# A change to a kernel

A Trainium2 kernel in raw Bass for eight cores. Each change is traced through the code before it is run; then its result is given, and at the end why.

## The inputs

From the reference program:

~~~python
kernel_name = 'mk_recurrent_d1_jaxref_r4_e6d03b'
_drawn_inputs = setup_inputs
def setup_inputs(seed: int=0):
    np.random.seed(seed)
    _w = jnp.asarray
    def _L0_attn_setup():
        import jax, jax.numpy as jnp
        import numpy as np
        B, S, D = (8, 512, 256)
        key = jax.random.key(seed)
        k1, k2, k3, k4 = jax.random.split(key, 4)
        x = jax.random.normal(k1, (B, S, D), dtype=jnp.float32)
        W0 = jax.random.normal(k2, (D, D), dtype=jnp.float32) / jnp.sqrt(jnp.float32(D))
        Wkv = jax.random.normal(k3, (2 * D, D), dtype=jnp.float32) / jnp.sqrt(jnp.float32(D))
        bkv = jax.random.normal(k4, (2 * D,), dtype=jnp.float32) * 0.01
        eta = jnp.float32(0.1)
        return {'x': x, 'W0': W0, 'Wkv': Wkv, 'bkv': bkv, 'eta': eta}
    _L0_attn_in = _L0_attn_setup()
    def _L0_ffn_setup():
        import jax, jax.numpy as jnp
        import numpy as np
        HIDDEN = 256
        NUM_EXPERTS = 16
        TOP_K = 6
        EPS = 1e-10
        key = jax.random.key(seed)
        k1, k2, k3, k4 = jax.random.split(key, 4)
        tokens = jax.random.normal(k1, (4, 512, HIDDEN), dtype=jnp.float32)
        bound = 1.0 / np.sqrt(HIDDEN)
        router_w = jax.random.uniform(k2, (NUM_EXPERTS, HIDDEN), jnp.float32, -bound, bound)
        router_b = jax.random.uniform(k3, (NUM_EXPERTS,), jnp.float32, -bound, bound)
        expert_w = jax.random.normal(k4, (NUM_EXPERTS, HIDDEN, HIDDEN), dtype=jnp.float32) / np.sqrt(HIDDEN)
        return {'tokens': tokens, 'router_w': router_w, 'router_b': router_b, 'expert_w': expert_w}
    _L0_ffn_in = _L0_ffn_setup()
    _d = {'L0_attn_x': _L0_attn_in['x'], 'L0_attn_W0': _L0_attn_in['W0'], 'L0_attn_Wkv': _L0_attn_in['Wkv'], 'L0_attn_bkv': _L0_attn_in['bkv'], 'L0_attn_eta': _L0_attn_in['eta'], 'L0_ffn_router_w': _L0_ffn_in['router_w'], 'L0_ffn_router_b': _L0_ffn_in['router_b'], 'L0_ffn_expert_w': _L0_ffn_in['expert_w']}
    _x0 = _d['L0_attn_x']
    _d['L0_attn_x'] = jax.random.normal(jax.random.fold_in(jax.random.key(seed), 1), (8, 1024, 256), dtype=_x0.dtype)
    del _x0
    return _d
def setup_inputs(seed=0):
    import zlib
    import numpy as np
    out = dict(_drawn_inputs(seed))
    spreads = {}
    factors = {'L0_attn_bkv': 200.0}
    for name, (base, spread) in spreads.items():
        noise = np.random.default_rng([zlib.crc32(name.encode()), seed]).standard_normal(out[name].shape)
        drawn = base * np.exp(spread * noise) if base else spread * noise
        out[name] = jnp.asarray(drawn.astype(out[name].dtype))
    for name, factor in factors.items():
        out[name] = (out[name] * factor).astype(out[name].dtype)
    return out
~~~

## The kernel

This version passes the check below. Parts that the changes do not touch are left out, as marked.

~~~python
import concourse.bass as bass
from concourse import mybir
from contextlib import ExitStack
FP32 = mybir.dt.float32
FP16 = mybir.dt.float16
INT32 = mybir.dt.int32
ALU = mybir.AluOpType
ACT = mybir.ActivationFunctionType
AX = mybir.AxisListType
P = 128
CORES = 8
BATCH, STEPS, D = 8, 1024, 256
COLS = D // CORES
CHUNKS = STEPS * BATCH // P
CHUNK_STEPS = P // BATCH
HALVES = D // P
EXPERTS, TOP_K = 16, 6
VR = COLS + EXPERTS
LN_EPS, EPS = 1e-5, 1e-10
X_SCALE = 256.0
W_TOP = 16384.0
EXPONENT = 0x7F800000
MAGIC = 0x5F3759DF
LOWEST = -3.4028234663852886e38
GROUP = 4
PAIRS = 48
GROUP_SPANS = [(n, n + GROUP) for n in range(0, PAIRS, GROUP)] + [(n, n + 2) for n in range(PAIRS, CHUNKS, 2)]
GROUPS = len(GROUP_SPANS)
GROUP_OF = [g for g, (a, b) in enumerate(GROUP_SPANS) for _ in range(a, b)]
GROUP_END = [b - 1 for _, b in GROUP_SPANS]
NORM_GROUPS = [(0, 2), (2, 8)] + [(n, n + 8) for n in range(8, CHUNKS, 8)]
NEWTON_STEPS = 3
EARLY_OPS = 3 * NEWTON_STEPS
EARLY_NORMS = 2
NORM_GROUP_OF = [n for n, (a, b) in enumerate(NORM_GROUPS) for _ in range(a, b)]
NORM, TURN, GRAM, SQUARE, PROD4 = 5, 4, 3, 2, 1
EXPERT_ITER = [j + (j < CHUNKS - 1) for j in range(CHUNKS)]
MARKED, CHOSEN, GATES = 1, 2, 3
GATE_ITER = [max(GROUP_END[GROUP_OF[j]] + GATES, j + (GROUP + GATES - 1 if j < PAIRS - GROUP else
                                                      GATES + 2 if j < PAIRS else GATES + 1))
             for j in range(CHUNKS)]
DIRECT = CHUNKS - 2
SUM_ITER = [GATE_ITER[j] + (j < DIRECT) for j in range(CHUNKS)]
SILU_ITER = [SUM_ITER[j] + 1 for j in GROUP_END]
BESIDE = [CHUNKS - 5, CHUNKS - 3]
LAST_ITER = CHUNKS - 1
STATS_ITER = [0 if j < 14 else 1 if j < 16 else j // GROUP * GROUP - 14 + j % GROUP // 2 for j in range(CHUNKS)]
X_RING = 8
Z_RING = 10
S_RING = 6
G_RING = 3
E_BANKS = 2
N2T = P - 16
FULL_M = 72
def program(nc, x_in, state_in, expert_in, bias_in, out):
    ctx = ExitStack()
    with ctx:
        def sb(name, shape, dt=FP32):
            return ctx.enter_context(nc.sbuf_tensor(name, shape, dt))
        def pb(name, shape):
            return ctx.enter_context(nc.psum_tensor(name, shape, FP32))
        def sem(name):
            return ctx.enter_context(nc.semaphore(name))
# ... lines 64 to 72 left out
        neg_g = sb("neg_g", [P, 1])
        ident = sb("ident", [P, P])
# ... lines 75 to 97 left out
        xs = sb("xs", [P, X_RING, D])
# ... lines 99 to 103 left out
        m4 = sb("m4", [P, 2, P])
        prod4 = sb("prod4", [P, 2, 64])
        prod8 = sb("prod8", [P, 2, 32])
        s0 = sb("s0", [P, S_RING, P])
        rvl = sb("rvl", [P, CHUNKS, COLS + VR + 2])
        err = sb("err", [P, CHUNKS, COLS])
        top = sb("top", [P, CHUNKS, 8])
        shift_l = sb("shift_l", [P, G_RING, GROUP, EXPERTS])
        ex = sb("ex", [P, G_RING, GROUP, EXPERTS])
        rest = sb("rest", [P, G_RING, GROUP, EXPERTS + 2])
        sel = sb("sel", [P, G_RING, GROUP, EXPERTS])
        sel_u = sb("sel_u", [P, G_RING, GROUP, EXPERTS])
        ex_sum = sb("ex_sum", [P, G_RING, GROUP])
# ... lines 117 to 133 left out
        sg = sb("sg", [P, G_RING, GROUP, COLS])
        result = z_sum
        t_bank = pb("t_bank", [P, HALVES, D])
        gram_bank = pb("gram_bank", [P, 512])
        power_bank = pb("power_bank", [P, 512])
        factor_bank = pb("factor_bank", [P, 512])
        eighth_bank = pb("eighth_bank", [P, 512])
        chain_bank = pb("chain_bank", [P, 512])
        e_bank = [pb(f"e_bank{n}", [P, EXPERTS, COLS]) for n in range(E_BANKS)]
        t_ps = t_bank[:, :, 0:P]
        gram_ps = gram_bank[:, 0:P]
        sq_w, p4_w, p4s_w = P - 16, P - 32, P - 16
        n2_ps, m2_ps = power_bank[0:sq_w, 0:sq_w], power_bank[:, P:P + sq_w]
        p4_ps = power_bank[:, 2 * P:2 * P + p4_w]
        p4s_ps, prod4_ps = factor_bank[:, 0:p4s_w], factor_bank[:, p4s_w:p4s_w + 96]
        eighth_ps, prod12_ps = eighth_bank[0:FULL_M, 0:64], eighth_bank[0:FULL_M, 32:64]
        prod8_ps = eighth_bank[0:64, 0:64]
        mem_ps, err_ps = chain_bank[:, 0:COLS + VR], chain_bank[:, P:P + COLS]
        grad_ps = chain_bank[:, 2 * P:2 * P + HALVES * COLS]
        norm_ps = e_bank[E_BANKS - 1][:, 0, 0:EXPERTS]
        x_parts = NORM_GROUPS
        x_loaded = [sem(f"x_loaded{n}") for n in range(len(x_parts))]
        w_loaded = sem("w_loaded")
        small_loaded = sem("small_loaded")
        stored = sem("stored")
# ... lines 159 to 162 left out
        masks_scaled = sem("masks_scaled")
# ... lines 164 to 181 left out
        turned = sem("turned")
# ... lines 183 to 186 left out
        m1_ready = sem("m1_ready")
# ... lines 188 to 197 left out
        s4_ready = sem("s4_ready")
        prod8_done = sem("prod8_done")
        eighths_ready = sem("eighths_ready")
        prod12_done = sem("prod12_done")
        s0_ready = sem("s0_ready")
        mem_done = sem("mem_done")
        resid_ready = sem("resid_ready")
        err_done = sem("err_done")
        err_ready = sem("err_ready")
        grad_done = sem("grad_done")
        state_ready = sem("state_ready")
        experts_done = sem("experts_done")
        experts_ready = sem("experts_ready")
        gated = sem("gated")
        gated_beside = sem("gated_beside")
        paired = sem("paired")
# ... lines 214 to 229 left out
        state = state_vr[:, :, 0:COLS]
        resid, value = rvl[:, :, 0:COLS], rvl[:, :, COLS:2 * COLS]
        logit, marked_logit = rvl[:, :, 2 * COLS:COLS + VR], rvl[:, :, 2 * COLS:]
        ROUTE, GUESS, NEWTON = 9, 5, 4 * NEWTON_STEPS
        def of(g):
            return slice(*GROUP_SPANS[g])
        def size(g):
            return GROUP_SPANS[g][1] - GROUP_SPANS[g][0]
        def end(g):
            return GROUP_SPANS[g][1]
        def chunk(j):
            return 0 <= j < CHUNKS
        G56, G58, G60, G62 = range(GROUPS - 4, GROUPS)
        def gated_by_vector(j):
            return j + 1 - sum(n <= j for n in BESIDE)
        def experts_at(k):
            return [j for j in range(CHUNKS) if EXPERT_ITER[j] == k]
        def group_after(k, lag):
            return [g for g in range(GROUPS) if GROUP_END[g] + lag == k]
# ... lines 249 to 280 left out
            def scaled_weights(h):
                pool.wait_ge(scale_step, 7)
                wide = w_scale[:].unsqueeze(2).broadcast_to([P, EXPERTS, COLS])
                nc.gpsimd.tensor_tensor(w_sq[:, h], w_raw[:, h], wide, ALU.mult).then_inc(w_scaled, 1)
            def low_weights(h):
                pool.wait_ge(w_scaled, h + 1)
                pool.wait_ge(w_high, h + 1)
                nc.gpsimd.tensor_tensor(w_lo[:, h], w_sq[:, h], w_hi[:, h], ALU.subtract).then_inc(w_low, 1)
# ... lines 289 to 308 left out
            def low_part(j):
                pool.wait_ge(xt_ready, 2 * (j + 1))
                r = j % X_RING
                nc.gpsimd.tensor_tensor(xt_lo[:, r].rearrange("p h t -> p (h t)"), xt[:, r].rearrange("p h t -> p (h t)"),
                                        xt_hi[:, r].rearrange("p h t -> p (h t)"), ALU.subtract).then_inc(lo_ready, 1)
            def first_factor(j):
                pool.wait_ge(m1_ready, j + 1)
                if j >= S_RING:
                    pool.wait_ge(err_done, j - S_RING + 1)
                nc.gpsimd.affine_select(out=s0[:, j % S_RING, :], in_=m1[:, j % 2, 1, :], compare_op=ALU.not_equal,
                                        fill=1.0, base=0, pattern=[[-1, P]],
                                        channel_multiplier=1).then_inc(first_ready, 1)
            def gate_beside(j):
                pool.wait_ge(experts_ready, j + 1)
                pool.wait_ge(gate_ready, GROUP_OF[j] + 1)
                pool.wait_ge(paired, j - 2)
                nc.gpsimd.tensor_tensor(prod[:, j % 3], z_raw[:, j % Z_RING],
                                        gate[:, j, :].unsqueeze(2).broadcast_to([P, EXPERTS, COLS]),
                                        ALU.mult).then_inc(gated_beside, 1)
# ... lines 328 to 339 left out
            def shift_logits(g):
                pool.wait_ge(top_ready, end(g))
                if g >= G_RING:
                    pool.wait_ge(ex_ready, g - G_RING + 1)
                nc.gpsimd.tensor_tensor(shift_l[:, g % G_RING, 0:size(g)], logit[:, of(g), :],
                                        top[:, of(g), 0:1].broadcast_to([P, size(g), EXPERTS]),
                                        ALU.subtract).then_inc(shifted_l, 1)
            def unscaled_choice(g):
                pool.wait_ge(route[g % G_RING], ROUTE * (g // G_RING) + 1)
                if g >= G_RING:
                    pool.wait_ge(gate_ready, g - G_RING + 1)
                nc.gpsimd.tensor_tensor(sel_u[:, g % G_RING, 0:size(g)], sel[:, g % G_RING, 0:size(g)],
                                        unscale[:].unsqueeze(1).broadcast_to([P, size(g), EXPERTS]),
                                        ALU.mult).then_inc(sel_scaled, 1)
            def before_silu(g):
                pool.wait_ge(summed, end(g))
                pool.wait_ge(eps_ready, g + 1)
                if g >= G_RING:
                    pool.wait_ge(silu_ready, g - G_RING + 1)
                nc.gpsimd.tensor_tensor(z[:, g % G_RING, 0:size(g)], z_sum[:, of(g), :],
                                        eps_term[:, of(g)].unsqueeze(2).broadcast_to([P, size(g), COLS]),
                                        ALU.add).then_inc(z_ready, 1)
            def readout(g):
                pool.wait_ge(err_ready, end(g))
                if g >= G_RING:
                    pool.wait_ge(sg_ready, g - G_RING + 1)
                nc.gpsimd.tensor_tensor(y[:, g % G_RING, 0:size(g)], err[:, of(g), :], value[:, of(g), :],
                                        ALU.add).then_inc(y_ready, 1)
            def output(g):
                pool.wait_ge(sg_ready, g + 1)
                nc.gpsimd.tensor_tensor(result[:, of(g), :], sg[:, g % G_RING, 0:size(g)], x_all[:, of(g), 0:COLS],
                                        ALU.add).then_inc(out_ready, 1)
# ... lines 372 to 426 left out
        def _(act):
# ... lines 428 to 430 left out
            def weight_squares():
                act.wait_ge(w_loaded, 16)
                nc.scalar.activation(w_sq[:].rearrange("p h e c -> p (h e c)"),
                                     w_raw[:].rearrange("p h e c -> p (h e c)"), ACT.Square).then_inc(w_squared, 1)
            def normalize(j):
                act.wait_ge(shift_ready, NORM_GROUP_OF[j] + 1)
                if NORM_GROUP_OF[j] < EARLY_NORMS:
                    act.wait_ge(early_rstd, NORM_GROUP_OF[j] + 1)
                if j >= X_RING:
                    act.wait_ge(grad_done, j - X_RING + 1)
                nc.scalar.activation(xs[:, j % X_RING, :], x_all[:, j, :], ACT.Identity, bias=shift[:, j:j + 1],
                                     scale=rstd[:, j:j + 1]).then_inc(xn_ready, 1)
            def experts_out(j):
                act.wait_ge(experts_done, j + 1)
                if j >= Z_RING:
                    act.wait_ge(gated, j - Z_RING + 1)
                nc.scalar.activation(z_raw[:, j % Z_RING], e_bank[j % E_BANKS][:], ACT.Copy).then_inc(experts_ready, 1)
            def turned_out(j):
                act.wait_ge(turned, j + 1)
                r = j % X_RING
                if j >= X_RING:
                    act.wait_ge(experts_done, j - X_RING + 1)
                    act.wait_ge(mem_done, j - X_RING + 1)
                nc.scalar.activation(xt_hi[:, r], t_ps, ACT.Copy).then_inc(xt_ready, 1)
                nc.scalar.activation(xt[:, r], t_ps, ACT.Copy).then_inc(xt_ready, 1)
            def squares_out(j):
                act.wait_ge(sq_done, j + 1)
                if j >= 2:
                    act.wait_ge(p4_done, j - 1)
                nc.scalar.activation(m2[0:sq_w, j % 2, P:P + sq_w], n2_ps, ACT.Copy).then_inc(n2_ready, 1)
            def turned_squares_out(j):
                act.wait_ge(sq_turned, j + 1)
                nc.scalar.activation(m2[:, j % 2, 0:sq_w], m2_ps, ACT.Copy).then_inc(m2_ready, 1)
            def fourths_out(j):
                act.wait_ge(p4_done, j + 1)
                if j >= 2:
                    act.wait_ge(prod12_done, j - 1)
                nc.scalar.activation(m4[:, j % 2, 0:p4_w], p4_ps, ACT.Copy).then_inc(m4_ready, 1)
            def product4_out(j):
                act.wait_ge(prod4_done, j + 1)
                if j >= 2:
                    act.wait_ge(prod8_done, j - 1)
                nc.scalar.activation(prod4[0:96, j % 2, :], prod4_ps[0:96, 32:96], ACT.Copy).then_inc(prod4_kept, 1)
            def eighths_out(j):
                act.wait_ge(prod8_done, j + 1)
                if j >= 2:
                    act.wait_ge(prod12_done, j - 1)
                nc.scalar.activation(prod8[0:64, j % 2, :], prod8_ps[:, 32:64], ACT.Copy).then_inc(eighths_ready, 1)
            def error_out(j):
                act.wait_ge(err_done, j + 1)
                nc.scalar.activation(err[:, j, :], err_ps, ACT.Copy).then_inc(err_ready, 1)
            def exponent(g):
                act.wait_ge(shifted_l, g + 1)
                if g >= G_RING:
                    act.wait_ge(route[g % G_RING], ROUTE * (g // G_RING - 1) + 3)
                nc.scalar.activation(ex[:, g % G_RING, 0:size(g)], shift_l[:, g % G_RING, 0:size(g)], ACT.Exp).then_inc(ex_ready, 1)
            def tanh(g):
                if g < G62:
                    act.wait_ge(z_ready, g + 1)
                else:
                    act.wait_ge(last_z_ready, 1)
                if g >= G_RING:
                    act.wait_ge(silu_ready, g - G_RING + 1)
                nc.scalar.activation(th[:, g % G_RING, 0:size(g)], z[:, g % G_RING, 0:size(g)], ACT.Tanh, scale=0.5).then_inc(th_ready, 1)
            weight_squares()
            normalize(0)
            normalize(1)
            turned_out(0)
            turned_out(1)
            act.wait_ge(zeros_ready, 5)
            squares_out(0)
            turned_squares_out(0)
# ... lines 503 to 506 left out
            normalize(2)
            eighths_out(0)
            fourths_out(1)
            turned_out(2)
            normalize(3)
            product4_out(1)
            error_out(0)
            eighths_out(1)
            turned_out(3)
            squares_out(2)
            turned_squares_out(2)
            normalize(4)
            normalize(5)
            fourths_out(2)
            turned_out(4)
            for k in range(1, LAST_ITER):
                if chunk(k + TURN):
                    turned_out(k + TURN)
                if chunk(k + PROD4):
                    product4_out(k + PROD4)
                if chunk(k):
                    error_out(k)
                if chunk(k + SQUARE):
                    squares_out(k + SQUARE)
                if chunk(k + NORM):
                    normalize(k + NORM)
                if chunk(k + SQUARE):
                    turned_squares_out(k + SQUARE)
                if chunk(k + PROD4):
                    eighths_out(k + PROD4)
                for g in group_after(k, MARKED):
                    exponent(g)
                for j in experts_at(k):
                    experts_out(j)
                if chunk(k + SQUARE):
                    fourths_out(k + SQUARE)
                for g in range(GROUPS):
                    if SILU_ITER[g] == k:
                        tanh(g)
            error_out(CHUNKS - 1)
            exponent(G62)
# ... lines 548 to 553 left out
        def _(dve):
            steps = [0]
            def link(ins):
                steps[0] += 1
                ins.then_inc(setup_step, 1)
                dve.wait_ge(setup_step, steps[0])
            def scaled_masks():
                dve.wait_ge(small_loaded, 32)
                link(nc.vector.tensor_scalar(neg_g[:], bias_eta[:, VR:], -2.0 / (BATCH * D * X_SCALE * X_SCALE), None,
                                             ALU.mult))
                dve.wait_ge(masks_ready, 2)
                nc.vector.tensor_scalar(masks[:], masks[:], neg_g[:], None, ALU.mult).then_inc(masks_scaled, 1)
            def first_state():
                w0, w_value = state_raw[:, :, 0:COLS], state_raw[:, :, COLS:2 * COLS]
                nc.vector.tensor_scalar(state_vr[:, :, COLS:], state_raw[:, :, COLS:], 1.0 / X_SCALE, None,
                                        ALU.mult).then_inc(vr_ready, 1)
                link(nc.vector.tensor_tensor(w0, w0, w_value, ALU.subtract))
                nc.vector.tensor_scalar(state, w0, 1.0 / X_SCALE, None, ALU.mult).then_inc(state_ready, 1)
                nc.vector.tensor_scalar(signed_bias[:, 0:COLS], bias_eta[:, 0:COLS], -1.0, None,
                                        ALU.mult).then_inc(bias_ready, 1)
                nc.vector.tensor_copy(signed_bias[:, COLS:], bias_eta[:, 0:VR]).then_inc(bias_ready, 1)
# ... lines 575 to 589 left out
            def scaled_deviations(n):
                c = slice(*NORM_GROUPS[n])
                dve.wait_ge(early_newton, EARLY_OPS * (n + 1))
                nc.vector.tensor_scalar(rstd[:, c], unscaled_rstd[:, c], X_SCALE, None, ALU.mult).then_inc(early_rstd, 1)
                nc.vector.scalar_tensor_tensor(out=shift[:, c], in0=neg_mean[:, c], scalar=X_SCALE,
                                               in1=unscaled_rstd[:, c], op0=ALU.mult,
                                               op1=ALU.mult).then_inc(shift_ready, 1)
            def weight_norms():
                dve.wait_ge(w_squared, 1)
                nc.vector.tensor_reduce(sq_part[:], w_sq[:].rearrange("p h e c -> p e h c"), AX.XY,
                                        ALU.add).then_inc(sq_ready, 1)
# ... lines 601 to 621 left out
            def high_weights(h):
                dve.wait_ge(scale_step, 7)
                wide = w_scale[:].unsqueeze(2).broadcast_to([P, EXPERTS, COLS])
                nc.vector.tensor_tensor(w_hi[:, h], w_raw[:, h], wide, ALU.mult).then_inc(w_high, 1)
            def statistics(j):
                dve.wait_ge(x_loaded[[a <= j < b for a, b in x_parts].index(True)], 16)
                if j >= 8:
                    dve.wait_ge(mv_ready, j - 7)
                nc.vector.bn_stats(stats[:, j % 8, :], x_all[:, j, :]).then_inc(stats_ready, 1)
            def mean_and_variance(j):
                dve.wait_ge(stats_ready, j + 1)
                nc.vector.bn_aggr(mv[:, j, :], stats[:, j % 8, :]).then_inc(mv_ready, 1)
            def guesses(n):
                c, base = slice(*NORM_GROUPS[n]), GUESS * n
                dve.wait_ge(mv_ready, NORM_GROUPS[n][1])
                nc.vector.tensor_scalar(vare[:, c], mv[:, c, 1], LN_EPS, None, ALU.add).then_inc(guess_step, 1)
                nc.vector.tensor_scalar(neg_half_v[:, c], mv[:, c, 1], LN_EPS, -0.5, ALU.add,
                                        ALU.mult).then_inc(guess_step, 1)
                nc.vector.tensor_scalar(neg_mean[:, c], mv[:, c, 0], -1.0, None, ALU.mult).then_inc(guess_step, 1)
                dve.wait_ge(guess_step, base + 1)
                nc.vector.tensor_scalar(half_bits[:, c], vare[:, c].bitcast(INT32), 1, None,
                                        ALU.logical_shift_right).then_inc(guess_step, 1)
                dve.wait_ge(guess_step, base + 4)
                nc.vector.tensor_scalar(root[0][:, c].bitcast(INT32), half_bits[:, c], -1.0, float(MAGIC), ALU.mult,
                                        ALU.add).then_inc(guess_step, 1)
            def masked_gram(j):
                dve.wait_ge(gram_done, j + 1)
                if j == 0:
                    dve.wait_ge(masks_scaled, 1)
                if j >= 2:
                    dve.wait_ge(sq_done, j - 1)
                    dve.wait_ge(first_ready, j - 1)
                nc.vector.tensor_tensor(m1[:, j % 2], gram_ps.unsqueeze(1).broadcast_to([P, 2, P]), masks[:],
                                        ALU.mult).then_inc(m1_ready, 1)
            def top_logits(j):
                dve.wait_ge(resid_ready, j + 1)
                nc.vector.max(top[:, j, :], logit[:, j, :]).then_inc(top_ready, 1)
            def second_factor(j):
                dve.wait_ge(p4_done, j + 1)
                r = j % S_RING
                nc.vector.tensor_tensor(s0[0:112, r, 16:P], s0[0:112, r, 16:P], p4s_ps[0:112, :],
                                        ALU.add).then_inc(s2_ready, 1)
            def third_factor(j):
                dve.wait_ge(prod4_kept, j + 1)
                r = j % S_RING
                nc.vector.tensor_tensor(s0[0:96, r, 32:P], s0[0:96, r, 32:P], prod4_ps[0:96, :],
                                        ALU.add).then_inc(s4_ready, 1)
            def fourth_factor(j):
                dve.wait_ge(prod12_done, j + 1)
                r = j % S_RING
                nc.vector.tensor_tensor(s0[0:64, r, 64:P], s0[0:64, r, 64:P], prod8_ps,
                                        ALU.add).then_inc(s0_ready, 1)
            def residual(j):
                dve.wait_ge(mem_done, j + 1)
                if j == 0:
                    dve.wait_ge(bias_ready, 2)
                nc.vector.tensor_tensor(rvl[:, j, 0:COLS + VR], mem_ps, signed_bias[:], ALU.add).then_inc(resid_ready, 1)
            def update(j):
                dve.wait_ge(grad_done, j + 1)
                dve.wait_ge(state_ready, j + 1)
                nc.vector.scalar_tensor_tensor(out=state, in0=grad_ps.rearrange("p (h c) -> p h c", h=HALVES),
                                               scalar=neg_g[:], in1=state, op0=ALU.mult,
                                               op1=ALU.add).then_inc(state_ready, 1)
            def gate_experts(j):
                dve.wait_ge(experts_ready, j + 1)
                dve.wait_ge(gate_ready, GROUP_OF[j] + 1)
                if 3 <= j < DIRECT + 3:
                    dve.wait_ge(paired, j - 2)
                if j >= DIRECT + 3:
                    dve.wait_ge(summed, j - 2)
                nc.vector.tensor_tensor(prod[:, j % 3], z_raw[:, j % Z_RING],
                                        gate[:, j, :].unsqueeze(2).broadcast_to([P, EXPERTS, COLS]),
                                        ALU.mult).then_inc(gated, 1)
            def sum_experts(j):
                if j < DIRECT:
                    dve.wait_ge(paired, j + 1)
                    terms = pair[:, j % 3]
                else:
                    dve.wait_ge(gated, gated_by_vector(j))
                    terms = prod[:, j % 3]
                nc.vector.tensor_reduce(z_sum[:, j, :], terms.rearrange("p e c -> p c e"), AX.X,
                                        ALU.add).then_inc(summed, 1)
            def mark(g):
                dve.wait_ge(top_ready, end(g))
                nc.vector.memset(top[:, of(g), TOP_K:8], LOWEST).then_inc(marked, 1)
            def replace(j):
                g = GROUP_OF[j]
                dve.wait_ge(marked, g + 1)
                if g >= G_RING:
                    dve.wait_ge(route[g % G_RING], ROUTE * (g // G_RING - 1) + 1)
                nc.vector.match_replace(rest[:, g % G_RING, j - GROUP_SPANS[g][0], :], top[:, j, :], marked_logit[:, j, :],
                                        LOWEST).then_inc(replaced, 1)
            def choose(g):
                r, n = g % G_RING, size(g)
                dve.wait_ge(replaced, end(g))
                dve.wait_ge(ex_ready, g + 1)
                if g >= G_RING:
                    dve.wait_ge(sel_scaled, g - G_RING + 1)
                nc.vector.scalar_tensor_tensor(out=sel[:, r, 0:n], in0=rest[:, r, 0:n, 0:EXPERTS], scalar=LOWEST,
                                               in1=ex[:, r, 0:n], op0=ALU.is_equal, op1=ALU.mult).then_inc(route[g % G_RING], 1)
            def both_sums(g):
                r, n = g % G_RING, size(g)
                dve.wait_ge(route[g % G_RING], ROUTE * (g // G_RING) + 1)
                nc.vector.tensor_reduce(sel_sum[:, r, 0:n], sel[:, r, 0:n], AX.X, ALU.add).then_inc(route[g % G_RING], 1)
                nc.vector.tensor_reduce(ex_sum[:, r, 0:n], ex[:, r, 0:n], AX.X, ALU.add).then_inc(route[g % G_RING], 1)
            def denominator(g):
                r, n = g % G_RING, size(g)
                dve.wait_ge(route[g % G_RING], ROUTE * (g // G_RING) + 3)
                nc.vector.scalar_tensor_tensor(out=denom[:, r, 0:n], in0=ex_sum[:, r, 0:n], scalar=EPS,
                                               in1=sel_sum[:, r, 0:n], op0=ALU.mult, op1=ALU.add).then_inc(route[g % G_RING], 1)
            def one_over_denominator(g):
                r, n = g % G_RING, size(g)
                dve.wait_ge(route[g % G_RING], ROUTE * (g // G_RING) + 4)
                nc.vector.reciprocal(rdenom[:, r, 0:n], denom[:, r, 0:n]).then_inc(route[g % G_RING], 1)
            def weights_total(g):
                r, n = g % G_RING, size(g)
                dve.wait_ge(route[g % G_RING], ROUTE * (g // G_RING) + 5)
                nc.vector.tensor_tensor(total[:, r, 0:n], sel_sum[:, r, 0:n], rdenom[:, r, 0:n],
                                        ALU.mult).then_inc(route[g % G_RING], 1)
            def guarded_total(g):
                r, n = g % G_RING, size(g)
                dve.wait_ge(route[g % G_RING], ROUTE * (g // G_RING) + 6)
                nc.vector.tensor_scalar(acc[:, r, 0:n], total[:, r, 0:n], EPS, None, ALU.max).then_inc(route[g % G_RING], 1)
                nc.vector.tensor_scalar(eps_term[:, of(g)], total[:, r, 0:n], EPS, None,
                                        ALU.mult).then_inc(eps_ready, 1)
            def one_over_total(g):
                r, n = g % G_RING, size(g)
                dve.wait_ge(route[g % G_RING], ROUTE * (g // G_RING) + 7)
                nc.vector.reciprocal(racc[:, r, 0:n], acc[:, r, 0:n]).then_inc(route[g % G_RING], 1)
            def gate_factor(g):
                r, n = g % G_RING, size(g)
                dve.wait_ge(route[g % G_RING], ROUTE * (g // G_RING) + 8)
                nc.vector.tensor_tensor(factor[:, r, 0:n], rdenom[:, r, 0:n], racc[:, r, 0:n],
                                        ALU.mult).then_inc(route[g % G_RING], 1)
            def gates(g):
                r, n = g % G_RING, size(g)
                dve.wait_ge(route[g % G_RING], ROUTE * (g // G_RING) + 9)
                dve.wait_ge(sel_scaled, g + 1)
                nc.vector.tensor_tensor(gate[:, of(g), :], sel_u[:, r, 0:n],
                                        factor[:, r, 0:n].unsqueeze(2).broadcast_to([P, n, EXPERTS]),
                                        ALU.mult).then_inc(gate_ready, 1)
            def silu(g):
                r, n = g % G_RING, size(g)
                dve.wait_ge(th_ready, g + 1)
                if g >= G_RING:
                    dve.wait_ge(sg_ready, g - G_RING + 1)
                nc.vector.scalar_tensor_tensor(out=silu2[:, r, 0:n], in0=th[:, r, 0:n], scalar=1.0, in1=z[:, r, 0:n],
                                               op0=ALU.add, op1=ALU.mult).then_inc(silu_ready, 1)
            def sum_before_silu(g):
                dve.wait_ge(summed, end(g))
                dve.wait_ge(eps_ready, g + 1)
                dve.wait_ge(silu_ready, g - G_RING + 1)
                nc.vector.tensor_tensor(z[:, g % G_RING, 0:size(g)], z_sum[:, of(g), :],
                                        eps_term[:, of(g)].unsqueeze(2).broadcast_to([P, size(g), COLS]),
                                        ALU.add).then_inc(last_z_ready, 1)
            def product(g):
                r, n = g % G_RING, size(g)
                dve.wait_ge(silu_ready, g + 1)
                dve.wait_ge(y_ready, g + 1)
                if g >= G_RING:
                    dve.wait_ge(out_ready, g - G_RING + 1)
                nc.vector.scalar_tensor_tensor(out=sg[:, r, 0:n], in0=silu2[:, r, 0:n], scalar=0.5, in1=y[:, r, 0:n],
                                               op0=ALU.mult, op1=ALU.mult).then_inc(sg_ready, 1)
# ... lines 785 to 813 left out
            high_weights(0)
            fourth_factor(0)
            second_factor(1)
            residual(0)
            high_weights(1)
            third_factor(1)
            statistics(8)
            masked_gram(2)
            top_logits(0)
            for j in range(9, 12):
                statistics(j)
            for j in range(8, 12):
                mean_and_variance(j)
            update(0)
            for j in range(12, 14):
                statistics(j)
                mean_and_variance(j)
            for k in range(1, LAST_ITER):
                routed, finished = group_after(k, CHOSEN), [g for g in range(GROUPS) if SILU_ITER[g] + 1 == k]
                fresh = [j for j in range(CHUNKS) if STATS_ITER[j] == k]
                if chunk(k + SQUARE):
                    masked_gram(k + SQUARE)
                if chunk(k - 1 + SQUARE):
                    second_factor(k - 1 + SQUARE)
                if chunk(k - 1 + PROD4):
                    fourth_factor(k - 1 + PROD4)
                residual(k)
                for g in group_after(k, MARKED):
                    mark(g)
                for g in routed:
                    choose(g)
                for j in range(CHUNKS):
# ... lines 846 to 865 left out
                    weights_total(g)
                for j in fresh:
                    if j + 1 == NORM_GROUPS[NORM_GROUP_OF[j]][1]:
                        guesses(NORM_GROUP_OF[j])
                for g in routed:
                    guarded_total(g)
                if not routed:
                    update(k)
                for g in group_after(k, MARKED):
                    for j in range(*GROUP_SPANS[g]):
                        replace(j)
                for g in routed:
                    one_over_total(g)
                if routed:
                    update(k)
                for g in routed:
                    gate_factor(g)
                for j in range(CHUNKS):
                    if SUM_ITER[j] == k:
                        sum_experts(j)
                for g in routed:
                    gates(g)
            choose(G60)
            sum_experts(CHUNKS - 6)
            both_sums(G60)
            fourth_factor(CHUNKS - 1)
            denominator(G60)
            residual(CHUNKS - 1)
            one_over_denominator(G60)
            weights_total(G60)
            top_logits(CHUNKS - 1)
            guarded_total(G60)
# ... lines 898 to 930 left out
        def _(pe):
            def transposes(j):
                pe.wait_ge(xn_ready, j + 1)
                if j >= 1:
                    pe.wait_ge(xt_ready, 2 * j)
                for h in range(HALVES):
                    last = nc.tensor.transpose(t_bank[:, h, 0:P], xs[:, j % X_RING, h * P:(h + 1) * P], ident[:])
                last.then_inc(turned, 1)
            def keep_warm(n):
                for _ in range(n):
                    nc.tensor.matmul(e_bank[0][:, 0:4, :], ident[:], ident[:], start=True, stop=True)
            def norms():
                pe.wait_ge(zeros_ready, 5)
                pe.wait_ge(sq_ready, 1)
                nc.tensor.matmul(norm_ps, ones[:], sq_part[:], start=True, stop=True).then_inc(norm_done, 1)
            def gram(j):
                pe.wait_ge(xt_ready, 2 * (j + 1))
                pe.wait_ge(lo_ready, j + 1)
                if j >= 1:
                    pe.wait_ge(m1_ready, j)
                hi, lo = xt_hi[:, j % X_RING], xt_lo[:, j % X_RING]
                for h in range(HALVES):
                    nc.tensor.matmul(gram_ps, hi[:, h, :], hi[:, h, :], start=(h == 0), stop=False)
                    nc.tensor.matmul(gram_ps, hi[:, h, :], lo[:, h, :], start=False, stop=False)
                for h in range(HALVES):
                    last = nc.tensor.matmul(gram_ps, lo[:, h, :], hi[:, h, :], start=False, stop=(h == HALVES - 1))
                last.then_inc(gram_done, 1)
            def squares(j):
                pe.wait_ge(m1_ready, j + 1)
                if j >= 1:
                    pe.wait_ge(m4_ready, j)
                m, mt = m1[:, j % 2, 0, :], m1[:, j % 2, 1, :]
                nc.tensor.matmul(n2_ps, m[:, 0:sq_w], mt[:, 16:P], start=True, stop=True).then_inc(sq_done, 1)
            def turned_squares(j):
                pe.wait_ge(n2_ready, j + 1)
                nc.tensor.transpose(m2_ps, m2[0:sq_w, j % 2, N2T:N2T + P], ident[0:sq_w, 0:sq_w]).then_inc(sq_turned, 1)
            def fourths(j):
                pe.wait_ge(m2_ready, j + 1)
                pe.wait_ge(first_ready, j + 1)
                if j >= 1:
                    pe.wait_ge(s4_ready, j)
                sq, sqt = m2[:, j % 2, 0:P], m2[:, j % 2, N2T:N2T + P]
                nc.tensor.matmul(p4_ps, sqt, sq[:, 0:p4_w], start=True, stop=True)
                nc.tensor.matmul(p4s_ps[0:112, :], sq[:, 0:112], s0[:, j % S_RING, 16:P], start=True,
                                 stop=True).then_inc(p4_done, 1)
            def product4(j):
                pe.wait_ge(m4_ready, j + 1)
                pe.wait_ge(s2_ready, j + 1)
                nc.tensor.matmul(prod4_ps[0:96, :], m4[:, j % 2, 0:96], s0[:, j % S_RING, 32:P], start=True,
                                 stop=True).then_inc(prod4_done, 1)
            def product8(j):
                pe.wait_ge(prod4_kept, j + 1)
                if j >= 1:
                    pe.wait_ge(s0_ready, j)
                nc.tensor.matmul(eighth_ps, m4[0:96, j % 2, 0:FULL_M], prod4[0:96, j % 2, :], start=True,
                                 stop=True).then_inc(prod8_done, 1)
            def product12(j):
                pe.wait_ge(eighths_ready, j + 1)
                nc.tensor.matmul(prod12_ps, m4[0:96, j % 2, 0:FULL_M], prod8[0:96, j % 2, :], start=False, stop=True,
                                 skip_group_check=True).then_inc(prod12_done, 1)
            def memory(j):
                pe.wait_ge(state_ready, j + 1)
                if j == 0:
                    pe.wait_ge(vr_ready, 1)
                for h in range(HALVES):
                    last = nc.tensor.matmul(mem_ps, xt[:, j % X_RING, h, :], state_vr[:, h, :], start=(h == 0),
                                            stop=(h == HALVES - 1))
                last.then_inc(mem_done, 1)
            def errors(j):
                pe.wait_ge(s0_ready, j + 1)
                pe.wait_ge(resid_ready, j + 1)
                nc.tensor.matmul(err_ps, s0[:, j % S_RING, :], resid[:, j, :], start=True,
                                 stop=True).then_inc(err_done, 1)
            def gradient(j):
                pe.wait_ge(err_ready, j + 1)
                for h in range(HALVES):
                    last = nc.tensor.matmul(grad_ps[:, h * COLS:(h + 1) * COLS],
                                            xs[:, j % X_RING, h * P:(h + 1) * P], err[:, j, :], start=True, stop=True)
                last.then_inc(grad_done, 1)
            def experts(j, part):
                if part == 0 and j == 0:
                    pe.wait_ge(scale_step, 7)
                    pe.wait_ge(w_high, HALVES)
                    pe.wait_ge(w_low, HALVES)
                if part == 0 and j >= E_BANKS:
                    pe.wait_ge(experts_ready, j - E_BANKS + 1)
                hi, lo, bank = xt_hi[:, j % X_RING], xt_lo[:, j % X_RING], e_bank[j % E_BANKS]
                x, w = ((hi[:, 0, :], w_hi[:, 0]), (hi[:, 0, :], w_lo[:, 0]), (hi[:, 1, :], w_hi[:, 1]),
                        (hi[:, 1, :], w_lo[:, 1]), (lo[:, 0, :], w_hi[:, 0]), (lo[:, 1, :], w_hi[:, 1]))[part]
                ins = nc.tensor.matmul(bank[:], x, w, start=(part == 0), stop=(part == 5))
                if part == 5:
                    ins.then_inc(experts_done, 1)
            pe.wait_ge(ident_ready, 1)
            keep_warm(12)
            transposes(0)
            keep_warm(3)
            transposes(1)
            norms()
            gram(0)
# ... lines 1030 to 1036 left out
            keep_warm(2)
            squares(1)
            product4(0)
            turned_squares(1)
            product8(0)
            fourths(1)
            transposes(2)
            product12(0)
            memory(0)
            product4(1)
            keep_warm(1)
            errors(0)
            product8(1)
            gram(2)
            gradient(0)
            transposes(3)
            product12(1)
            squares(2)
            turned_squares(2)
            gram(3)
            fourths(2)
            transposes(4)
            for k in range(1, LAST_ITER):
                memory(k)
                experts(k - 1, 0)
                if chunk(k + TURN):
                    transposes(k + TURN)
# ... lines 1064 to 1069 left out
                experts(k - 1, 3)
                product8(k + PROD4)
                experts(k - 1, 4)
                if chunk(k + SQUARE):
                    turned_squares(k + SQUARE)
                experts(k - 1, 5)
                gradient(k)
                if chunk(k + GRAM):
                    gram(k + GRAM)
                if chunk(k + SQUARE):
                    fourths(k + SQUARE)
                product12(k + PROD4)
            memory(CHUNKS - 1)
            for part in range(3):
                experts(CHUNKS - 2, part)
            errors(CHUNKS - 1)
            for part in range(3, 6):
                experts(CHUNKS - 2, part)
            for part in range(6):
                experts(CHUNKS - 1, part)
def kernel(L0_attn_x, L0_attn_W0, L0_attn_Wkv, L0_attn_bkv, L0_attn_eta, L0_ffn_router_w, L0_ffn_router_b,
# ... lines 1091 to 1094 left out
    def turned(a, core, axis):
        a = np.asarray(a)
        head, tail = np.split(a, [core * COLS], axis=axis)
        return np.concatenate([tail, head], axis=axis)
    def halves(w):
        return np.ascontiguousarray(w.reshape(HALVES, P, -1).transpose(1, 0, 2))
# ... lines 1101 to 1105 left out
    for core in range(CORES):
# ... lines 1107 to 1117 left out
    args = [nc.dram_tensor(n, a.shape, mybir.dt.from_np(a.dtype), kind="ExternalInput").ap()
            for n, a in in_maps[0].items()]
    out = nc.dram_tensor("out_rows", (P, CHUNKS, COLS), FP32, kind="ExternalOutput").ap()
# ... lines 1121 to 1125 left out
~~~

## The check

Each version is built for the chip and then run in the instruction-level simulator with its race detector on. The run must end, and the outputs must be finite and agree with the reference within bounds. A version can fail by a data race, a semaphore race, a deadlock, NaN or inf, wrong values, a read of memory that it has not written, or a refusal by the build. The simulator fills memory that was never written with NaN and refuses most reads of bytes that still belong to an earlier tile.

## Change 1, to the kernel above

~~~diff
--- before.py
+++ after.py
@@ -107,6 +107,7 @@
         s0 = sb("s0", [P, S_RING, P])
         rvl = sb("rvl", [P, CHUNKS, COLS + VR + 2])
         err = sb("err", [P, CHUNKS, COLS])
+        err_scaled = sb("err_scaled", [P, 2, COLS])
         top = sb("top", [P, CHUNKS, 8])
         shift_l = sb("shift_l", [P, G_RING, GROUP, EXPERTS])
         ex = sb("ex", [P, G_RING, GROUP, EXPERTS])
@@ -137,7 +138,7 @@
         gram_bank = pb("gram_bank", [P, 512])
         power_bank = pb("power_bank", [P, 512])
         factor_bank = pb("factor_bank", [P, 512])
-        eighth_bank = pb("eighth_bank", [P, 512])
+        state_bank = pb("state_bank", [P, 512])
         chain_bank = pb("chain_bank", [P, 512])
         e_bank = [pb(f"e_bank{n}", [P, EXPERTS, COLS]) for n in range(E_BANKS)]
         t_ps = t_bank[:, :, 0:P]
@@ -146,10 +147,10 @@
         n2_ps, m2_ps = power_bank[0:sq_w, 0:sq_w], power_bank[:, P:P + sq_w]
         p4_ps = power_bank[:, 2 * P:2 * P + p4_w]
         p4s_ps, prod4_ps = factor_bank[:, 0:p4s_w], factor_bank[:, p4s_w:p4s_w + 96]
-        eighth_ps, prod12_ps = eighth_bank[0:FULL_M, 0:64], eighth_bank[0:FULL_M, 32:64]
-        prod8_ps = eighth_bank[0:64, 0:64]
+        eighth_ps, prod12_ps = t_bank[0:FULL_M, 0, P:P + 64], t_bank[0:FULL_M, 0, P + 32:P + 64]
+        prod8_ps = t_bank[0:64, 0, P:P + 64]
         mem_ps, err_ps = chain_bank[:, 0:COLS + VR], chain_bank[:, P:P + COLS]
-        grad_ps = chain_bank[:, 2 * P:2 * P + HALVES * COLS]
+        state_ps = state_bank[:, 0:HALVES * COLS]
         norm_ps = e_bank[E_BANKS - 1][:, 0, 0:EXPERTS]
         x_parts = NORM_GROUPS
         x_loaded = [sem(f"x_loaded{n}") for n in range(len(x_parts))]
@@ -204,6 +205,7 @@
         resid_ready = sem("resid_ready")
         err_done = sem("err_done")
         err_ready = sem("err_ready")
+        step_ready = sem("step_ready")
         grad_done = sem("grad_done")
         state_ready = sem("state_ready")
         experts_done = sem("experts_done")
@@ -479,6 +481,16 @@
             def error_out(j):
                 act.wait_ge(err_done, j + 1)
                 nc.scalar.activation(err[:, j, :], err_ps, ACT.Copy).then_inc(err_ready, 1)
+            def error_scaled(j):
+                act.wait_ge(err_done, j + 1)
+                if j == 0:
+                    act.wait_ge(masks_scaled, 1)
+                nc.scalar.activation(err_scaled[:, j % 2, :], err_ps, ACT.Copy, scale=neg_g[:]).then_inc(step_ready, 1)
+            def update(j):
+                act.wait_ge(grad_done, j + 1)
+                act.wait_ge(state_ready, j + 1)
+                nc.scalar.activation(state, state_ps.rearrange("p (h c) -> p h c", h=HALVES),
+                                     ACT.Copy).then_inc(state_ready, 1)
             def exponent(g):
                 act.wait_ge(shifted_l, g + 1)
                 if g >= G_RING:
@@ -510,8 +522,10 @@
             turned_out(2)
             normalize(3)
             product4_out(1)
+            error_scaled(0)
             error_out(0)
             eighths_out(1)
+            update(0)
             turned_out(3)
             squares_out(2)
             turned_squares_out(2)
@@ -524,12 +538,12 @@
                     turned_out(k + TURN)
                 if chunk(k + PROD4):
                     product4_out(k + PROD4)
-                if chunk(k):
-                    error_out(k)
+                error_scaled(k)
                 if chunk(k + SQUARE):
                     squares_out(k + SQUARE)
                 if chunk(k + NORM):
                     normalize(k + NORM)
+                error_out(k)
                 if chunk(k + SQUARE):
                     turned_squares_out(k + SQUARE)
                 if chunk(k + PROD4):
@@ -538,6 +552,7 @@
                     exponent(g)
                 for j in experts_at(k):
                     experts_out(j)
+                update(k)
                 if chunk(k + SQUARE):
                     fourths_out(k + SQUARE)
                 for g in range(GROUPS):
@@ -676,12 +691,6 @@
                 if j == 0:
                     dve.wait_ge(bias_ready, 2)
                 nc.vector.tensor_tensor(rvl[:, j, 0:COLS + VR], mem_ps, signed_bias[:], ALU.add).then_inc(resid_ready, 1)
-            def update(j):
-                dve.wait_ge(grad_done, j + 1)
-                dve.wait_ge(state_ready, j + 1)
-                nc.vector.scalar_tensor_tensor(out=state, in0=grad_ps.rearrange("p (h c) -> p h c", h=HALVES),
-                                               scalar=neg_g[:], in1=state, op0=ALU.mult,
-                                               op1=ALU.add).then_inc(state_ready, 1)
             def gate_experts(j):
                 dve.wait_ge(experts_ready, j + 1)
                 dve.wait_ge(gate_ready, GROUP_OF[j] + 1)
@@ -824,7 +833,6 @@
                 statistics(j)
             for j in range(8, 12):
                 mean_and_variance(j)
-            update(0)
             for j in range(12, 14):
                 statistics(j)
                 mean_and_variance(j)
@@ -869,15 +877,11 @@
                         guesses(NORM_GROUP_OF[j])
                 for g in routed:
                     guarded_total(g)
-                if not routed:
-                    update(k)
                 for g in group_after(k, MARKED):
                     for j in range(*GROUP_SPANS[g]):
                         replace(j)
                 for g in routed:
                     one_over_total(g)
-                if routed:
-                    update(k)
                 for g in routed:
                     gate_factor(g)
                 for j in range(CHUNKS):
@@ -999,13 +1003,16 @@
             def errors(j):
                 pe.wait_ge(s0_ready, j + 1)
                 pe.wait_ge(resid_ready, j + 1)
+                if j >= 1:
+                    pe.wait_ge(err_ready, j)
                 nc.tensor.matmul(err_ps, s0[:, j % S_RING, :], resid[:, j, :], start=True,
                                  stop=True).then_inc(err_done, 1)
             def gradient(j):
-                pe.wait_ge(err_ready, j + 1)
+                pe.wait_ge(step_ready, j + 1)
                 for h in range(HALVES):
-                    last = nc.tensor.matmul(grad_ps[:, h * COLS:(h + 1) * COLS],
-                                            xs[:, j % X_RING, h * P:(h + 1) * P], err[:, j, :], start=True, stop=True)
+                    last = nc.tensor.matmul(state_ps[:, h * COLS:(h + 1) * COLS],
+                                            xs[:, j % X_RING, h * P:(h + 1) * P], err_scaled[:, j % 2, :],
+                                            start=False, stop=True, skip_group_check=True)
                 last.then_inc(grad_done, 1)
             def experts(j, part):
                 if part == 0 and j == 0:
@@ -1020,6 +1027,10 @@
                 ins = nc.tensor.matmul(bank[:], x, w, start=(part == 0), stop=(part == 5))
                 if part == 5:
                     ins.then_inc(experts_done, 1)
+            def begin_state():
+                pe.wait_ge(state_ready, 1)
+                nc.tensor.matmul(state_ps.rearrange("p (h c) -> p h c", h=HALVES), ident[:], state, start=True,
+                                 stop=False, skip_group_check=True)
             pe.wait_ge(ident_ready, 1)
             keep_warm(12)
             transposes(0)
@@ -1040,17 +1051,17 @@
             turned_squares(1)
             product8(0)
             fourths(1)
+            product12(0)
             transposes(2)
-            product12(0)
             memory(0)
             product4(1)
-            keep_warm(1)
+            begin_state()
             errors(0)
             product8(1)
             gram(2)
             gradient(0)
+            product12(1)
             transposes(3)
-            product12(1)
             squares(2)
             turned_squares(2)
             gram(3)
~~~

### Trace

1. The diff, hunk by hunk.
 - New SBUF `err_scaled` [P, 2, COLS].
 - `eighth_bank` becomes `state_bank`; the bank count is unchanged.
 - `eighth_ps`, `prod12_ps`, `prod8_ps` move to `t_bank[.., 0, P:P+64]`; `grad_ps` becomes `state_ps = state_bank[:, 0:64]`.
 - New semaphore `step_ready`.
 - ScalarE gains `error_scaled` and `update`; the order of `error_out` changes.
 - VectorE loses `update`.
 - TensorE: `errors` waits on `err_ready`; `gradient` accumulates into `state_ps`; new `begin_state`; `product12` now precedes `transposes`.

2. Space. `t_bank` is [P, 2, 256] fp32 = 2048 bytes, one bank. `t_ps` takes columns 0:128 and 256:384 of it; the eighths take 128:192. The bytes are disjoint. PSUM banks: t, gram, power, factor, state, chain, two e banks, which is 8. `err_scaled` adds 256 bytes per partition. Nothing overflows.

3. Does a transpose into `t_bank` disturb the eighths? `product8` has start=True and clears bits over the whole bank on the quadrants it writes (72 rows, so three quadrants). `product12` has start=False on columns 160:192, and must find the bits set by `product8`. A transpose between them would clear those bits, as the Trainium skill's PSUM page says of a start. Prologue order for j=0: `product8(0)`, `fourths(1)`, `product12(0)`, `transposes(2)`: none between. For j=1: `product8(1)`, `gram(2)`, `gradient(0)`, `product12(1)`, `transposes(3)`: none between. In the loop, `transposes(k+TURN)` precedes `product8(k+PROD4)`, and `product12` ends the trip. The left-out TensorE lines lie between `transposes` and `experts(k-1, 3)`, before `product8`. The pairs stay whole. Conversely, `product8`'s start clears bits under the transposes' data, not the data, and these transposes never accumulate. Values survive.

4. Do readers collide with writers in `t_bank`? Readers are ScalarE (`turned_out`, `eighths_out`) and VectorE (`fourth_factor`); the writer is TensorE. The old bank gave separation; now the question is a bank × quadrant overlap of different columns.
 - TensorE `product8(j)` against ScalarE `turned_out`: loop trip k=1: `transposes(5)`, then `product8(2)`, which waits `prod4_kept >= 3`. ScalarE issues `turned_out(5)` before `product4_out(2)`, whose completion raises `prod4_kept`. The Trainium skill calls the ScalarE queue strict FIFO, but FIFO issue is not a completion claim; a chain is wanted. `product4_out(2)` reads another bank. ScalarE instructions run through one pipe in order, with overlap of the fixed parts, so a completion of the later instruction follows the earlier's PSUM reads.

5. The same pair in the prologue: `transposes(2)`, later `product4(1)`, `product8(1)` waiting `prod4_kept >= 2`. ScalarE: `turned_out(2)`, `normalize(3)`, `product4_out(1)`. Again `turned_out` precedes. For `transposes(1)` and `product8(0)`: `turned_out(1)` precedes `squares_out(0)`, on which `fourths(0)` and so `prod4_kept >= 1` depend. Then `transposes(2)` waits `xt_ready >= 4`.

6. TensorE `transposes` against ScalarE `eighths_out` and VectorE `fourth_factor`. `transposes(2)` follows `product12(0)`, which waits `eighths_ready >= 1`; ScalarE is past. Does VectorE's `fourth_factor(0)`, reading `prod8_ps` after `prod12_done >= 1`, stand clear of `transposes(2)`? `transposes(j)` waits only `xn_ready >= j+1` and `xt_ready >= 2j`. For j=2: `xn_ready >= 3` from `normalize(2)`, which is issued before `eighths_out(0)`, and `xt_ready >= 4`. Neither depends on `s0_ready`. So `product12(0)` completes, raising `prod12_done`; VectorE starts to read quadrants 0 and 1, columns 128:192, of `t_bank`, while TensorE at once writes all four quadrants of the same bank with `transposes(2)`. `s0_ready` is first waited on by `errors(0)` and `product8(1)`, both after `transposes(2)`.

7. Can another wait order step 6? Between `product12(0)` and `transposes(2)` the diff prints no instruction; `product12(0)` immediately precedes `transposes(2)`. `transposes(2)` waits for values reached earlier: `xt_ready >= 4` comes from `turned_out(1)`, ahead of `eighths_out(0)` on ScalarE, and `normalize(2)` is printed just ahead of `eighths_out(0)`, which `product12(0)` already awaited. So both waits are met by the time of issue, and `fourth_factor(0)` is released by the very instruction in front of the transpose. No line orders them. `product12(1)` and `transposes(3)` repeat it: `xn_ready >= 4`, `xt_ready >= 6`, both early.

8. In the loop the same question: trip k ends with `product12(k+1)`; trip k+1 opens with `memory(k+1)`, `experts(k, 0)`, `transposes(k+5)`. `memory(k+1)` waits `state_ready >= k+2`, raised by ScalarE `update(k)`, which depends on `gradient(k)`, before `product12(k+1)`. VectorE's `fourth_factor(k+1)` comes in its trip k+2's slot (`fourth_factor(k-1+PROD4)` with k+1 gives k+1), after `masked_gram` and `second_factor`. Nothing waits `s0_ready >= k+2` before `transposes(k+5)`. The gap is there on every trip. Overlap in time is likely in the prologue and possible in the loop.

9. The state bank. `begin_state` reads `state`, waits `state_ready >= 1`, and writes with start, setting bits on all four quadrants and 64 columns. `gradient` adds with start=False. The start comes before `gradient(0)`, and no other writer uses the bank. `update(0)` waits `grad_done >= 1` and writes `state` in SBUF while `memory(0)` reads it earlier: `grad_done` follows `mem_done` on TensorE, which completes matmuls in order. `begin_state` likewise precedes. `gradient(k)` writes the bank while `update(k-1)` read it: `memory(k)` waits `state_ready >= k+1`, so it is closed. The accumulated value scales by `neg_g` via `err_scaled`, per-partition and uniform from `bias_eta`; the arithmetic agrees. `ACT.Copy` with a pointer scale is a builder matter, not decided here; the skill allows pointer scales generally.

10. `err_scaled` slot j % 2: `error_scaled(j)` writes after `err_done >= j+1`; `gradient(j-2)` finished before `errors(j)`, since `memory(j)` awaited `update(j-1)`. `errors(j)` waits `err_ready >= j`, so `err_ps` is not overwritten before `error_out(j-1)` has read it. `chain_bank`: does `memory(k)`, now released by `update(k-1)`, write it while `error_out(k-1)` reads? `error_out(k-1)` is issued ahead of `update(k-1)` on ScalarE in the loop and in the prologue, and completes ahead through the in-order pipe. `xs` reuse still waits on `grad_done`. The last error at CHUNKS-1 needs no gradient.

11. Weighing. The state accumulation, its slots and its bits hold. The fault met first is a PSUM bank conflict: `transposes(2)` writes `t_bank` beside `fourth_factor(0)` reading it, with no semaphore between; the PSUM page counts different columns of one bank × quadrant as a collision. It recurs each trip. A race detector at bank granularity would report it at the prologue; at byte granularity the columns are disjoint and it could go unseen unless accesses coincide. The forecast is a data race in `t_bank`.

Verdict before the run: it fails with a data race (chance of passing: 24 in 100).

### Result

The version failed with a data race.

~~~text
PsumBankConflict: PSUM bank conflict (core 0): DVE READ(t_bank) and the earlier PE WRITE(t_bank) both use PSUM bank 0, partitions 0-31, and nothing orders them: the earlier instruction is PE instruction #54 and engine DVE is only synchronized with PE instructions through #52.
Prior Instruction I-5983 :  PE Matmult out=[dt.float32@t_bank_set+256:[[512, 128], [1, 128]]] in=[dt.float32@ident_set:[[128, 128], [1, 128]], dt.float32@xs_set+640:[[2048, 128], [1, 128]]] start_tensor_calc=True stop_tensor_calc=True is_transpose=True tile_size=(128, 128) tile_position=(0, 0)  update:S[turned]++1
Current Instruction I-3491 : DVE TensorTensor wait:S[prod12_done]>=1 out=[dt.float32@s0_set+64:[[768, 64], [1, 64]]] in=[dt.float32@s0_set+64:[[768, 64], [1, 64]], dt.float32@t_bank_set+128:[[512, 64], [1, 64]]] op=AluOpType.add  update:S[s0_ready]++1
~~~

## Trying a fix

Steps 6, 7 and 8 found this: `PE` #54 is the second transpose of `transposes(2)`, #52 is `product12(0)`, and the `DVE` read is `fourth_factor(0)`. A repair needs, if the eighths stay in `t_bank`, the `fourth_factor` reads and the transposes ordered, here by `s0_ready` waits in `transposes`, and `fourth_factor(1)` issued before `masked_gram(3)`, lest `transposes(3)` deadlock; issued early, it is given an `s4_ready` wait for `third_factor(1)`.

~~~diff
--- before.py
+++ after.py
@@ -684,4 +684,5 @@
             def fourth_factor(j):
                 dve.wait_ge(prod12_done, j + 1)
+                dve.wait_ge(s4_ready, j + 1)
                 r = j % S_RING
                 nc.vector.tensor_tensor(s0[0:64, r, 64:P], s0[0:64, r, 64:P], prod8_ps,
@@ -834,4 +835,5 @@
             for j in range(8, 12):
                 mean_and_variance(j)
+            fourth_factor(1)
             for j in range(12, 14):
                 statistics(j)
@@ -844,5 +846,5 @@
                 if chunk(k - 1 + SQUARE):
                     second_factor(k - 1 + SQUARE)
-                if chunk(k - 1 + PROD4):
+                if k > 1 and chunk(k - 1 + PROD4):
                     fourth_factor(k - 1 + PROD4)
                 residual(k)
@@ -938,4 +940,6 @@
                 if j >= 1:
                     pe.wait_ge(xt_ready, 2 * j)
+                if j >= 2:
+                    pe.wait_ge(s0_ready, max(min(j - 1, 2), j - 3))
                 for h in range(HALVES):
                     last = nc.tensor.transpose(t_bank[:, h, 0:P], xs[:, j % X_RING, h * P:(h + 1) * P], ident[:])
~~~

Each transpose now waits for the `fourth_factor` of the last `product12` ahead of it: counts 1, 2, 2, then `j - 3`. That also separates `turned_out` from the VectorE read. In trip k, `fourth_factor(k)` needs only `gram(k + 2)`, `fourths(k + 1)` and `product12(k)`, all from before the transpose. The risks are a cycle through left-out Pool or VectorE lines, or a second hidden bank conflict; both look less likely than a pass. Chance of passing: 77 in 100.

The patched version passed the check.

The run confirms the waits in `transposes`; nothing was run on a chip. TensorE gives up overlap with `fourth_factor`. "A repair needs" the early `fourth_factor(1)` is false: `gram(3)` already puts it after `transposes(3)`, which could wait for 1; `transposes(4)` needs 2. "Each transpose" is false: 0 and 1 do not wait. "needs only" is false: VectorE takes its queue in order, so `fourth_factor(k)` also stands behind all of trip `k - 1` there, part of it left out; that no cycle runs through those lines rests on the run, not on the printed code.

## Why change 1 failed

The deciding rule, from the Trainium skill's PSUM page: accesses of two engines to one bank in the same 32-partition quadrant must be ordered, even for disjoint columns. Before the change the eighths had `eighth_bank`, which no transpose touched, and `product8` waited on `s0_ready`.

On a chip overlapping accesses raise `PSUM_COLLISION` and can return wrong data; whether this pair overlaps in time is not run.

The trace in hindsight. The forecast was right. Step 6 decided it, and step 7 closed off other waits for that pair.

Step 7's last sentence, that `product12(1)` and `transposes(3)` repeat it, is false. On VectorE `fourth_factor(1)` comes in trip 1, behind `masked_gram(3)`, which waits for `gram(3)`; `gram(3)` waits for `xt_ready` at 8 from `turned_out(3)`, so `transposes(3)` is finished before that read. The transpose left unordered against `fourth_factor(1)` in the prologue is `transposes(4)`. The patched version moves that read into the prologue, and only so needs a count of 2 at `transposes(3)`.

Step 8 is false where it says `fourth_factor(k+1)` "comes in its trip k+2's slot": `fourth_factor(k - 1 + PROD4)` with PROD4 = 1 puts it in trip k+1. Also false there is "The gap is there on every trip", repeated in step 11 as "It recurs each trip": with 64 chunks, `chunk(k + TURN)` lets no transpose run in trips 60 to 62.

Steps 3 and 5 lean partly on left-out lines. The result settles step 11's doubt: the detector judges two engines' accesses to PSUM, as in this pair, by bank and partitions, even where the bytes are disjoint. No second fault showed in the patched version.

To carry over. When a change moves a PSUM view into free columns of a bank that another chain uses, list every engine's access to that bank and find the chain of waits ordering each cross-engine pair that shares a 32-partition quadrant; disjoint columns do not separate them.
